# A change to a kernel

A Trainium2 kernel in raw Bass. Each change is traced through the code before it is run; then its result is given, and at the end why.

## The inputs

From the reference program:

~~~python
kernel_name = 'mk_conv_attn_hybrid_d2_conv_nchw128_c48a10'
~~~

The reference program's inputs, by name, type and shape:

~~~text
x: float32 [4, 128, 64, 64]
L0_conv_norm_w: float32 [128]
L0_conv_norm_b: float32 [128]
L0_conv_Wq: float32 [128, 128]
L0_conv_bq: float32 [128]
L0_conv_Wk: float32 [128, 128]
L0_conv_bk: float32 [128]
L0_conv_Wv: float32 [128, 128]
L0_conv_bv: float32 [128]
L0_conv_Wo: float32 [128, 128]
L0_conv_bo: float32 [128]
L1_attn_W_kv: float32 [2048, 128]
L1_attn_q_proj: float32 [8, 128]
L1_ffn_router_w: float32 [128, 8]
L1_ffn_router_b: float32 [8]
L1_ffn_expert_w: float32 [8, 128, 128]
L1_ffn_expert_b: float32 [8, 128]
~~~

## The kernel

This version passes the check below. Parts that the changes do not touch are left out, as marked.

~~~python
# ... lines 1 to 3 stand in the diff
F32 = mybir.dt.float32
F32R = mybir.dt.float32r
ALU = mybir.AluOpType
ACT = mybir.ActivationFunctionType
AX = mybir.AxisListType
ds = bass.ds
C = 128
# ... lines 11 to 17 stand in the diff
    QT = QB // C
    NB = N // QB
    KT = N // C
    CK = N // BANK
    GT = BANK // C
# ... lines 23 to 28 stand in the diff
    LEAD = KT + 4
    QRING = 3
    x_v = x.rearrange("b c h w -> b c (h w)")
    with ExitStack() as ctx:
        def sb(name, shape, dt=F32):
            return ctx.enter_context(nc.sbuf_tensor(name, shape, dt))
# ... lines 35 to 45 stand in the diff
        p_hi, p_lo = sb("p_hi", [C, RING, QB], F32R), sb("p_lo", [C, RING, QB], F32R)
# ... lines 47 to 53 stand in the diff
        bvo = sb("bvo", [C, 1])
        bn = sb("bn", [C, CK, 6])
# ... lines 56 to 59 left out
        epsc = sb("epsc", [C, 1])
# ... lines 61 to 64 left out
        rb_sb = sb("rb_sb", [C, 2, QB])
        inv_d = nc.dram_tensor("inverse_rows", (BLOCKS, C * QT), F32, kind="Internal").ap()
        def psum(name, shape):
# ... lines 68 to 74 stand in the diff
        gn_pe, gn_ln, gn_rs, h_done = sem("gn_pe"), sem("gn_ln"), sem("gn_rs"), sem("h_done")
        kp_pe, k_cp, k_cp32, k_diff, k_h, k_l = (sem(n) for n in ("kp_pe", "k_cp", "k_cp32", "k_diff", "k_h", "k_l"))
        vp_pe, v_h, v_l = sem("vp_pe"), sem("v_h"), sem("v_l")
        q_pe, q_h, q_l = sem("q_pe"), sem("q_h"), sem("q_l")
        m_pe, m_max, nm_done, sh_done = sem("m_pe"), sem("m_max"), sem("nm_done"), sem("sh_done")
        s_pe, exp_done, hi_done, lo_done, sum_done, pv_pe = (
            sem(n) for n in ("s_pe", "exp_done", "hi_done", "lo_done", "sum_done", "pv_pe"))
        den_pe, inv_done, inv_out, on_done, t_done = (
            sem(n) for n in ("den_pe", "inv_done", "inv_out", "on_done", "t_done"))
        rb_in = [sem(f"rb_in{i}") for i in range(2)]
        BN = CK + 3
        block = ctx.enter_context(nc.Block())
        def after(eng, s, count):
            if count > 0:
                eng.wait_ge(s, count)
# ... lines 90 to 108 left out
        def _(sp):
# ... lines 110 to 115 left out
            for b in range(B):
                if b + 1 < B:
                    sp.wait_ge(x_in, 32 * (b + 1))
                    after(sp, t_out, 16 * b * NB)
                    for c in range(2):
                        sp.dma_start(xb[:, (b + 1) % 2, c * N // 2:(c + 1) * N // 2],
# ... lines 122 to 127 stand in the diff
                    after(sp, on_done, n - 1)
# ... lines 129 to 135 stand in the diff
            nc.gpsimd.memset(gavg[:], float(GROUPS) / C).then_inc(const_a, 1)
            nc.gpsimd.memset(epsc[:], EPS).then_inc(const_b, 1)
            nc.gpsimd.memset(ones[:], 1.0).then_inc(const_b, 1)
# ... lines 139 to 158 left out
            def difference(c):
# ... lines 160 to 165 left out
                nc.gpsimd.tensor_tensor(kd[:, second], k32[:, c % 2, HALF:BANK], k32[:, c % 2, 0:HALF],
                                        ALU.subtract).then_inc(k_diff, 1)
            for c in range(CK):
                difference(c)
# ... lines 170 to 175 stand in the diff
                if g < TILES and wrapped(g, GT + 2) is not None:
                    key_low(*wrapped(g, GT + 2))
        @block.tensor
        def _(pe):
# ... lines 180 to 185 left out
            def project_q(n):
# ... lines 187 to 193 left out
                if n >= 2 and n % NB == 0:
                    pe.wait_ge(k_diff, (n // NB) * CK + 5)
                if n % NB == NB - 1:
                    after(pe, gn_step, (n // NB + 1) * 4 + 2 if n // NB + 1 < B else 0)
                if n >= 2 and n % NB == 1:
# ... lines 199 to 204 stand in the diff
                pe.wait_ge(h_done, b * CK + c + 1)
                if b == 0:
                    after(pe, k_cp32, c - 1)
                    dst = om_ps[:, c % 2, :]
# ... lines 209 to 218 left out
            def project_v(b, c):
# ... lines 220 to 223 left out
                else:
# ... lines 225 to 229 left out
                    if c >= 7:
                        pe.wait_ge(inv_done, n + 1)
                for i in range(GT):
# ... lines 233 to 238 stand in the diff
                if c == 0:
# ... lines 240 to 273 left out
            def denominators(n):
                pe.wait_ge(sum_done, (n + 1) * KT)
                pe.wait_ge(q_l, min(n + 3, BLOCKS))
                if n % NB == NB - 1 and n + 1 < BLOCKS:
                    pe.wait_ge(v_l, (n // NB + 1) * CK + 7)
# ... lines 279 to 284 stand in the diff
            pe.wait_ge(w_in, 160)
            pe.wait_ge(const_b, 5)
            pe.transpose(om_ps[:, 0, 0:C], wv[:], ident[:]).then_inc(wt_pe, 1)
# ... lines 288 to 300 left out
            for g in range(TILES + LAG):
# ... lines 302 to 308 left out
                if g < TILES:
# ... lines 310 to 313 left out
                    if wrapped(g, 2 * GT) is not None:
                        project_v(*wrapped(g, 2 * GT))
                    if n and t == den_slot(i):
# ... lines 317 to 322 stand in the diff
        @block.scalar
        def _(act):
# ... lines 325 to 358 left out
            def high(g):
                act.wait_ge(exp_done, g + 1)
                after(act, pv_pe, g - RING + 1)
                nc.scalar.copy(p_hi[:, g % RING, :], pf[:, g % RING, :]).then_inc(hi_done, 1)
# ... lines 363 to 367 left out
            def normalise(b, c):
                act.wait_ge(gn_step, b * 4 + 4)
                if b:
# ... lines 371 to 376 stand in the diff
            act.wait_ge(wp_pe, 1)
            nc.scalar.copy(wvo[:], om_ps[:, 0, 0:C]).then_inc(wp_cp, 1)
# ... lines 379 to 389 left out
            for g in range(TILES + 1):
# ... lines 391 to 395 left out
                if g < TILES:
# ... lines 397 to 402 left out
                    if g and wrapped(g - 1, 2 * GT) is not None:
                        high_v(*wrapped(g - 1, 2 * GT))
                    if t == q_slot(i) + 1 and n + 2 < BLOCKS:
# ... lines 406 to 411 stand in the diff
                        if t >= KT - CK:
                            normalise(b + 1, t - (KT - CK))
        @block.vector
        def _(dve):
# ... lines 416 to 498 left out
            def scale_shift(b):
                dve.wait_ge(gn_rs, b + 1)
                nc.vector.tensor_tensor(ga[:], gst[:, 5:6], gnw, ALU.mult).then_inc(gn_tmp, 1)
                dve.wait_ge(gn_tmp, b * 2 + 2)
# ... lines 503 to 508 stand in the diff
            channel_moments(0)
# ... lines 510 to 521 left out
            for g in range(TILES + 1):
# ... lines 523 to 527 left out
                if g < TILES:
# ... lines 529 to 532 left out
                    if g and wrapped(g - 1, 2 * GT) is not None:
                        low_v(*wrapped(g - 1, 2 * GT))
                    if n and t == den_slot(i) + 1:
# ... lines 536 to 541 stand in the diff
                        moments(b + 1, 2 * (i - 1) + t // 20)
                    if i == NB - 3 and b + 1 < B:
# ... lines 544 to 547 left out
                        if t == 15:
# ... lines 549 to 555 stand in the diff
    E = router_w.shape[1]
    TOK = BANK
    SUPERS = N // TOK
    NBLK = B * SUPERS
    TT = TOK // C
    QUAD = 32
# ... lines 562 to 564 left out
    NP, NV, NX = 8, 9, 7
    HALF = HEADS // 2
    YP = HEADS + 1
    GATE = 22
    FAR = 1.0e30
# ... lines 570 to 576 stand in the diff
        def psum(name, shape):
# ... lines 578 to 601 stand in the diff
        sk = sb("sk", [C, HEADS, TOK])
        bq = sb("bq", [C, 3, HALF, TOK])
# ... lines 604 to 608 left out
        v_r, rs_r = sb("v_r", [C, TOK]), sb("rs_r", [C, TOK])
# ... lines 610 to 612 left out
        top1, top2, place1, place2, share, gap = (sb(n, [C, GRP]) for n in ("top1", "top2", "place1", "place2", "share", "gap"))
# ... lines 614 to 621 stand in the diff
        g_ps = psum("g_ps", [C, 2, BANK])
        mo_ps = psum("mo_ps", [C, BANK])
        st_ps = psum("st_ps", [C, BANK])
        tp_in = [sem(f"tp_in{i}") for i in range(NP)]
        tv_in = [sem(f"tv_in{i}") for i in range(NV)]
# ... lines 627 to 636 stand in the diff
        k_pe, k_act, s_pe = sem("k_pe"), sem("k_act"), sem("s_pe")
        m_dve, d_dve, e_act, u_dve, ri_dve, b_dve = (
            sem(n) for n in ("m_dve", "d_dve", "e_act", "u_dve", "ri_dve", "b_dve"))
# ... lines 640 to 647 left out
        def after(eng, s, count):
            if count > 0:
                eng.wait_ge(s, count)
# ... lines 651 to 669 left out
        def _(sp):
# ... lines 671 to 676 stand in the diff
                if i >= NV:
                    sp.wait_ge(t_out[i % NV], 16 * (i // NV))
                sp.dma_start(tv[:, i % NV, :], t_dram[:, b * N + s * TOK:b * N + (s + 1) * TOK]).then_inc(tv_in[i % NV], 16)
            def store(i):
                s, b, cols = place(i)
# ... lines 682 to 693 stand in the diff
                sp.wait_ge(b_dve, s + 1)
                for g in range(4):
                    sp.dma_start(rows_d[s, :, g, :], b_r[QUAD * g:QUAD * g + 2 * B, :]).then_inc(rows_out, 16)
            def weight_spread(i, j):
# ... lines 698 to 727 stand in the diff
                    store(f - 1)
# ... lines 729 to 744 left out
            for r in range(NV):
# ... lines 746 to 771 stand in the diff
            def low(i):
# ... lines 773 to 775 left out
            def add_head(v, h):
# ... lines 777 to 785 left out
                if h == HALF - 1 or h == HEADS - 1:
                    s, b, cols = place(v)
                    lo = h - (HALF - 1)
# ... lines 789 to 795 stand in the diff
                    if stage(k + 1) and h == 1:
# ... lines 797 to 802 left out
        def _(pe):
# ... lines 804 to 822 stand in the diff
                    mm = pe.matmul(st_ps[QUAD * b:QUAD * (b + 1), :], ez[:], sq[:, b, :], start=False, stop=True)
                mm.then_inc(lg_pe, 1)
            def turn_logits(s):
                pe.wait_ge(lg_act, s + 1)
                for c in range(TT):
                    mm = pe.transpose(st_ps[:, c * C:(c + 1) * C], l_sb[:, c * C:(c + 1) * C], ident[:])
# ... lines 829 to 844 left out
            def value(v, h):
# ... lines 846 to 848 left out
                project(v_ps[:, h % 2, :], h, 1, v).then_inc(v_pe, 1)
            def row_sums(k, half):
                s, b, cols = place(k)
# ... lines 852 to 857 stand in the diff
                    mm = pe.matmul(row_ps[QUAD * g:QUAD * (g + 1), :], qz[:, h, 7 - r:7 - r + QUAD], sk[:, h, :],
                                   start=(b == 0 and half == 0), stop=(b == B - 1 and half == 1))
# ... lines 860 to 868 left out
            def expert_bias(f):
                s, b, cols = place(f)
                after(pe, out_dve, f)
                pe.matmul(mo_ps[:], eb_hi[:, b, :], gt[:, s % 2, :], start=True, stop=False)
                pe.matmul(mo_ps[:], eb_lo[:, b, :], gt[:, s % 2, :], start=False, stop=False)
# ... lines 874 to 899 stand in the diff
                    if stage(f) and h == 0:
# ... lines 901 to 925 left out
        @block.scalar
# ... lines 927 to 944 stand in the diff
                after(act, v_pe, (i - NX + 1) * HEADS)
                nc.scalar.copy(xh[:, i % NX, :], xf[:]).then_inc(xh_act, 1)
# ... lines 947 to 952 left out
            def old_weight(v, h):
                q = 2 * v + h // HALF
                act.wait_ge(b_in[q % 3], 16 * (q // 3 + 1))
                after(act, y_pool, (v - 1) * YP + (HALF if h < HALF else YP))
                nc.scalar.activation(ay[:, h, :], bq[:, q % 3, h % HALF, :], ACT.Identity, bias=ones[:],
# ... lines 958 to 964 stand in the diff
                nc.scalar.copy(l_sb[:], st_ps[:]).then_inc(lg_act, 1)
# ... lines 966 to 968 left out
            def gate_scale(s):
                act.wait_ge(var2_dve, s + 1)
                after(act, gate, GATE * s)
                nc.scalar.activation(rst2[:], var2[:], ACT.Ln, bias=epsc[:]).then_inc(ln2_act, 1)
                act.wait_ge(ln2_act, s + 1)
                nc.scalar.activation(rst2[:], rst2[:], ACT.Exp, scale=-0.5).then_inc(rst2_act, 1)
# ... lines 975 to 1002 stand in the diff
                    if stage(v):
# ... lines 1004 to 1034 left out
                    if norm2_at(j, 2) is not None and h == 4:
                        s = norm2_at(j, 2)
                        act.wait_ge(gate, GATE * s + 15)
                        nc.scalar.activation(share[:], gap[:], ACT.Tanh, scale=0.5).then_inc(th_act, 1)
                    if norm2_at(j, 2) is not None and h == 7:
                        hold_gates(norm2_at(j, 2))
# ... lines 1041 to 1050 stand in the diff
                after(dve, d_dve, s)
                nc.vector.tensor_tensor_scan(m_r[:], row_ps[:], zeros[:], LOWEST if s == 0 else m_r[:, TOK - 1:TOK],
                                             ALU.max, ALU.add).then_inc(m_dve, 1)
# ... lines 1054 to 1097 left out
            def token_variance(s):
                x = turned()
                dve.wait_ge(msq2_act, s + 1)
                nc.vector.tensor_tensor(var2[:].unsqueeze(2), x[:, :, E + 1:E + 2], msq2[:].unsqueeze(2),
                                        ALU.subtract).then_inc(gate, 1)
                dve.wait_ge(gate, GATE * s + 1)
                nc.vector.tensor_scalar(var2[:], var2[:], 0.0, None, ALU.max).then_inc(var2_dve, 1)
            def gates(s, slot):
# ... lines 1106 to 1150 left out
                if slot == 6:
                    ready(20)
                    hi, lo = g32[:, :, 0:16], g32[:, :, 16:32]
# ... lines 1154 to 1177 stand in the diff
            for b in range(B):
                rows = slice(QUAD * b, QUAD * (b + 1))
                nc.vector.tensor_copy(eb_hi[rows, b, :], ebf[rows, :]).then_inc(cst0, 1)
            dve.wait_ge(cst0, 1 + B)
            for b in range(B):
# ... lines 1183 to 1189 stand in the diff
                v, f = j - V_LAG, j - F_LAG
# ... lines 1191 to 1222 left out
def hybrid_layers(nc, x, norm_w, norm_b, Wq, bq, Wk, bk, Wv, bv, Wo, bo, W_kv, q_proj, router_w, router_b,
# ... lines 1224 to 1231 stand in the diff
_OUTS = [((4, 128, 64, 64), 'float32')]
# ... lines 1233 to 1243 left out
    for i, (shape, dtype) in enumerate(_OUTS):
# ... lines 1245 to 1250 left out
~~~

## The check

Each version is built for the chip and then run in the instruction-level simulator with its race detector on. The run must end, and the outputs must be finite and agree with the reference within bounds. A version can fail by a data race, a semaphore race, a deadlock, NaN or inf, wrong values, a read of memory that it has not written, or a refusal by the build. The simulator fills memory that was never written with NaN and refuses most reads of bytes that still belong to an earlier tile. The race detector takes semaphore waits and drains, with what follows from them, as order. Queue order serves between TensorE's matmuls and transposes, except in the row-tile case below; on another engine it does not order a compute instruction's write after an earlier compute instruction's read, whatever the distance. It also counts as data races, when nothing orders them, two engines on one PSUM bank and 32-partition quadrant, reads included; two matmuls from different row tiles of one tiling mode into one bank and quadrant; and two Pool instructions in which different Q7 cores both read or both write the same 16 partitions, the cores being counted from each operand's start partition. A wait on an engine's compute instruction covers its earlier compute instructions. Most reads of SBUF or PSUM bytes last written under another tensor's name are refused, padding included.

## Change 1, to the kernel above

~~~diff
--- before.py
+++ after.py
@@ -1,3 +1,4 @@
+from collections import namedtuple
 from contextlib import ExitStack
 import concourse.bass as bass
 from concourse import mybir
@@ -11,7 +12,9 @@
 BANK = 512
 GROUPS = 32
 EPS = 1e-5
-def softmax_attention(nc, x, norm_w, norm_b, Wq, bq, Wk, bk, Wv, bv, Wo, bo, t_dram):
+Both = namedtuple("Both", "tp rb ident w_hi w_lo ew rwz mc")
+def softmax_attention(nc, x, norm_w, norm_b, Wq, bq, Wk, bk, Wv, bv, Wo, bo, W_kv, router_w, expert_w, t_dram, rs_d,
+                      both, tok_out):
     B, _, H, W = x.shape
     N = H * W
     QB = BANK
@@ -23,6 +26,11 @@
     BLOCKS = B * NB
     TILES = BLOCKS * KT
     HALF = 2 * C
+    QUAD = 32
+    E = router_w.shape[1]
+    HEADS = W_kv.shape[0] // (2 * C)
+    W_AT, E_AT, L_AT = BLOCKS - 6, BLOCKS - 5, BLOCKS - 2
+    W_SLOTS = (5, 10, 15, 26)
     SCALE = float(C) ** -0.5
     LAG = 3
     RING = 4
@@ -35,11 +43,10 @@
         def sem(name):
             return ctx.enter_context(nc.semaphore(name))
         xb = sb("xb", [C, 2, N])
-        hn = sb("hn", [C, N])
+        hn, k32 = both.tp[:].rearrange("p a n -> p (a n)"), both.rb
         kp = sb("kp", [C, N], F32R)
         kd = sb("kd", [C, N])
         kd_hi, kd_lo = sb("kd_hi", [C, N], F32R), sb("kd_lo", [C, N], F32R)
-        k32 = sb("k32", [C, 2, BANK])
         v_hi, v_lo = sb("v_hi", [C, KT, C], F32R), sb("v_lo", [C, KT, C], F32R)
         q_hi, q_lo = sb("q_hi", [C, QRING, QB], F32R), sb("q_lo", [C, QRING, QB], F32R)
         pf = sb("pf", [C, RING, QB])
@@ -47,7 +54,13 @@
         shift = sb("shift", [C, 2, QB], F32R)
         wq, wk, wv, wo = (sb(n, [C, C]) for n in ("wq", "wk", "wv", "wo"))
         wvo, wvT = sb("wvo", [C, C]), sb("wvT", [C, C])
-        ident, gavg = sb("ident", [C, C]), sb("gavg", [C, C])
+        ident, gavg, center = both.ident, sb("gavg", [C, C]), sb("center", [C, C])
+        w_hi, w_lo = (w[:].rearrange("p h w c -> p (h w c)") for w in (both.w_hi, both.w_lo))
+        ew, rwz, mc = both.ew[:].rearrange("p e c -> p (e c)"), both.rwz, both.mc
+        rw, wsum = sb("rw", [C, router_w.shape[1]]), sb("wsum", [C, 2 * HEADS])
+        wkv = kd[:, 0:4 * BANK].rearrange("p (x c) -> p x c", c=C)
+        ewf, lsq = kd[:, 4 * BANK:6 * BANK], kd[:, 0:4 * BANK].rearrange("p (b n) -> p b n", n=BANK)
+        v_r, rs_r = kd[:, 4 * BANK:5 * BANK], kd[:, 5 * BANK:6 * BANK]
         ones, ones_r = sb("ones0", [C, C]), sb("ones_r", [C, C], F32R)
         cols = sb("cols", [C, 6])
         gnw, gnb, bqc, bkc, bvc, boc = (cols[:, i:i + 1] for i in range(6))
@@ -68,7 +81,13 @@
             return ctx.enter_context(nc.psum_tensor(name, shape, F32))
         s_ps, m_ps, om_ps = psum("s_ps", [C, 2, BANK]), psum("m_ps", [C, 2, BANK]), psum("om_ps", [C, 2, BANK])
         sum_ps, pj_ps = psum("sum_ps", [C, BANK]), psum("pj_ps", [C, BANK])
-        w_in, x_in, t_out = sem("w_in"), sem("x_in"), sem("t_out")
+        w_in, x_in, t_out = sem("w_in"), sem("x_in"), tok_out
+        wkv_in, tp_in, rs_out, rb2_in = sem("wkv_in0"), sem("tp_in_first"), sem("rs_out0"), sem("rb_in_first")
+        cst, ctr, wsum_done, wc_done, wt_pe2, wt_hi, wt_lo = (
+            sem(n) for n in ("cst", "ctr", "wsum_done", "wc_done", "wt_pe2", "wt_hi0", "wt_lo0"))
+        ec_pe, ec_act, sqa_act, mean_pe, m2_act, sqmean_pe, diff_dve, var_dve, ln_act, rs_act = (
+            sem(n + "_0") for n in ("ec_pe", "ec_act", "sqa_act", "mean_pe", "m2_act", "sqmean_pe", "diff_dve", "var_dve",
+                                    "ln_act", "rs_act"))
         const_a, const_b = sem("const_a"), sem("const_b")
         wt_pe, wt_cp, wp_pe, wp_cp = sem("wt_pe"), sem("wt_cp"), sem("wp_pe"), sem("wp_cp")
         bn_done, gn_step, gn_tmp = sem("bn_done"), sem("gn_step"), sem("gn_tmp")
@@ -122,6 +141,24 @@
                                      x_v[b + 1, :, c * N // 2:(c + 1) * N // 2]).then_inc(x_in, 16)
                 for i in range(NB):
                     n = b * NB + i
+                    if n == W_AT - 1:
+                        sp.wait_ge(k_l, B * CK)
+                        sp.dma_start(wkv, W_kv.rearrange("(h d two) c -> d h two c", h=HEADS, two=2)).then_inc(wkv_in, 16)
+                        sp.dma_start(ewf.rearrange("p (e c) -> p e c", c=C), expert_w.rearrange("e c d -> c e d")).then_inc(wkv_in, 16)
+                        sp.dma_start(rw[:], router_w).then_inc(wkv_in, 16)
+                    if n == L_AT - 1:
+                        sp.wait_ge(q_pe, BLOCKS)
+                        sp.wait_ge(t_out, 16 * n)
+                        for m in range(2 * B):
+                            u, a = divmod(m, B)
+                            sp.dma_start(both.tp[:, m, :], t_dram[:, a * N + u * QB:a * N + (u + 1) * QB]).then_inc(tp_in, 16)
+                    if n == L_AT:
+                        sp.wait_ge(rs_act, 1)
+                        for a in range(B):
+                            sp.dma_start(rs_d[0, a:a + 1, :], rs_r[QUAD * a:QUAD * a + 1, :]).then_inc(rs_out, 16)
+                        sp.wait_ge(rs_out, 16 * B)
+                        for a in range(2):
+                            sp.dma_start(both.rb[:, a, :], rs_d[0, a:a + 1, :].to_broadcast([C, QB])).then_inc(rb2_in, 16)
                     sp.wait_ge(inv_done, n + 1)
                     sp.dma_start(inv_d[n].rearrange("(p i) -> p i", i=QT), rinv[:, n % 2, :]).then_inc(inv_out, 16)
                     sp.wait_ge(inv_out, 16 * (n + 1))
@@ -129,7 +166,8 @@
                     sp.dma_start(rb_sb[:, n % 2, :], inv_d[n:n + 1, :].to_broadcast([C, QB])).then_inc(rb_in[n % 2], 16)
                     sp.wait_ge(t_done, n + 1)
                     sp.dma_start(t_dram[:, n * QB:(n + 1) * QB], xb[:, b % 2, i * QB:(i + 1) * QB]).then_inc(t_out, 16)
-            sp.wait_ge(t_out, 16 * BLOCKS)
+            sp.wait_ge(tp_in, 16 * 2 * B)
+            sp.wait_ge(rb2_in, 32)
         @block.gpsimd
         def _(pool):
             nc.gpsimd.memset(ident[:], 0.0).then_inc(const_a, 1)
@@ -170,6 +208,8 @@
                 if c:
                     key_low(0, c - 1)
             key_low(0, CK - 1)
+            nc.gpsimd.memset(mc[:], 1.0 / C).then_inc(cst, 1)
+            nc.gpsimd.memset(rwz[:], 0.0).then_inc(cst, 1)
             for g in range(TILES + 1):
                 if g >= 1:
                     low(g - 1)
@@ -199,6 +239,10 @@
                     pe.wait_ge(v_l, (n // NB) * CK + 4)
                 if n >= 2 and n % NB == 2:
                     pe.wait_ge(v_l, (n // NB) * CK + (CK if n > NB else 6))
+                if n == W_AT + 2:
+                    pe.wait_ge(wt_lo, 3)
+                if n == E_AT + 2:
+                    pe.wait_ge(ec_act, 3)
                 s = n % NB
                 pe.matmul(pj_ps[:], wq[:], hn[:, s * QB:(s + 1) * QB], start=True, stop=True).then_inc(q_pe, 1)
             def project_k(b, c):
@@ -233,6 +277,41 @@
                     kt = c * GT + i
                     mm = pe.matmul(pj_ps[:, i * C:(i + 1) * C], hn[:, kt * C:(kt + 1) * C], wvo[:], start=True, stop=True)
                 mm.then_inc(vp_pe, 1)
+            def turn_weights(g):
+                pe.wait_ge(wc_done, g + 1)
+                if g == 0:
+                    pe.wait_ge(inv_done, W_AT)
+                elif g < 3:
+                    pe.wait_ge(wt_lo, g)
+                else:
+                    pe.wait_ge(q_l, W_AT + 3)
+                for i in range(GT):
+                    mm = pe.transpose(pj_ps[:, i * C:(i + 1) * C], wkv[:, g * GT + i, :], ident[:])
+                mm.then_inc(wt_pe2, 1)
+            def center_experts(g):
+                pe.wait_ge(ctr, 1)
+                pe.wait_ge(wkv_in, 48)
+                if g == 0:
+                    pe.wait_ge(inv_done, E_AT)
+                else:
+                    pe.wait_ge(ec_act, g)
+                if g < 2:
+                    pe.matmul(pj_ps[:], center[:], ewf[:, g * BANK:(g + 1) * BANK], start=True, stop=True).then_inc(ec_pe, 1)
+                else:
+                    pe.matmul(pj_ps[:, 0:E], center[:], rw[:], start=True, stop=True).then_inc(ec_pe, 1)
+            def token_means():
+                pe.wait_ge(tp_in, 16 * 2 * B)
+                pe.wait_ge(cst, 2)
+                pe.wait_ge(inv_done, L_AT)
+                for a in range(B):
+                    mm = pe.matmul(pj_ps[QUAD * a:QUAD * (a + 1), :], mc[:], both.tp[:, a, :], start=True, stop=True)
+                mm.then_inc(mean_pe, 1)
+            def token_square_means():
+                pe.wait_ge(m2_act, 1)
+                pe.wait_ge(sqa_act, B)
+                for a in range(B):
+                    mm = pe.matmul(pj_ps[QUAD * a:QUAD * (a + 1), :], mc[:], lsq[:, a, :], start=True, stop=True)
+                mm.then_inc(sqmean_pe, 1)
             def row_scores(j):
                 n, c, b, i = at(j)
                 chunk, sub = divmod(c, QT)
@@ -279,6 +358,10 @@
                 elif n % NB == NB - 2 and n // NB + 1 < B:
                     pe.wait_ge(k_diff, (n // NB + 2) * CK)
                 after(pe, inv_done, n)
+                if n == W_AT:
+                    pe.wait_ge(wt_lo, 4)
+                if n == L_AT:
+                    pe.wait_ge(diff_dve, 1)
                 for i in range(QT):
                     mm = pe.matmul(pj_ps[:, i:i + 1], den[:, i * C:(i + 1) * C], ones[:, 0:1], start=True, stop=True)
                 mm.then_inc(den_pe, 1)
@@ -317,6 +400,14 @@
                         denominators(n - 1)
                     if t == q_slot(i) and n + 2 < BLOCKS:
                         project_q(n + 2)
+                    if n == W_AT and t - 2 in W_SLOTS:
+                        turn_weights(W_SLOTS.index(t - 2))
+                    if n == E_AT and t in (6, 9, 12):
+                        center_experts(t // 3 - 2)
+                    if n == L_AT and t == 5:
+                        token_means()
+                    if n == L_AT and t == 9:
+                        token_square_means()
                     if i == NB - 3 and t == 12 and b + 1 < B:
                         group_means(b + 1)
             denominators(BLOCKS - 1)
@@ -371,6 +462,31 @@
                     act.wait_ge(q_pe, b * NB)
                 nc.scalar.activation(hn[:, c * BANK:(c + 1) * BANK], xb[:, b % 2, c * BANK:(c + 1) * BANK], ACT.Identity,
                                      bias=gb[:], scale=ga[:]).then_inc(h_done, 1)
+            def high_weights(g):
+                act.wait_ge(wt_pe2, g + 1)
+                nc.scalar.copy(w_hi[:, g * BANK:(g + 1) * BANK], pj_ps[:]).then_inc(wt_hi, 1)
+            def hold_experts(g):
+                act.wait_ge(ec_pe, g + 1)
+                if g < 2:
+                    nc.scalar.copy(ew[:, g * BANK:(g + 1) * BANK], pj_ps[:]).then_inc(ec_act, 1)
+                else:
+                    act.wait_ge(cst, 2)
+                    nc.scalar.copy(rwz[:, 0:E], pj_ps[:, 0:E]).then_inc(ec_act, 1)
+            def square_tokens(a):
+                act.wait_ge(tp_in, 16 * 2 * B)
+                act.wait_ge(wt_pe2, 4)
+                nc.scalar.activation(lsq[:, a, :], both.tp[:, a, :], ACT.Square).then_inc(sqa_act, 1)
+            def square_of_means():
+                act.wait_ge(mean_pe, 1)
+                act.wait_ge(ec_pe, 2)
+                nc.scalar.activation(v_r, pj_ps[:], ACT.Square).then_inc(m2_act, 1)
+            def token_scale(part):
+                if part == 0:
+                    act.wait_ge(var_dve, 1)
+                    nc.scalar.activation(rs_r, v_r, ACT.Ln, bias=epsc[:]).then_inc(ln_act, 1)
+                else:
+                    act.wait_ge(ln_act, 1)
+                    nc.scalar.activation(rs_r, rs_r, ACT.Exp, scale=-0.5).then_inc(rs_act, 1)
             nc.scalar.preload_act_table_set("natural_log_exp_and_others")
             act.wait_ge(wt_pe, 1)
             nc.scalar.copy(wvT[:], om_ps[:, 0, 0:C]).then_inc(wt_cp, 1)
@@ -406,6 +522,16 @@
                         high_q(n + 2)
                     if t == 29 and n + 1 < BLOCKS:
                         shifts(n + 1)
+                    if n == W_AT and t - 3 in W_SLOTS:
+                        high_weights(W_SLOTS.index(t - 3))
+                    if n == E_AT and t in (7, 10, 13):
+                        hold_experts(t // 3 - 2)
+                    if n == L_AT and 4 <= t < 4 + B:
+                        square_tokens(t - 4)
+                    if n == L_AT and t == 8:
+                        square_of_means()
+                    if n == L_AT and t in (13, 15):
+                        token_scale(t // 15)
                     if i == NB - 3 and b + 1 < B:
                         if t == 14:
                             group_scale(b + 1)
@@ -503,6 +629,25 @@
                 nc.vector.tensor_tensor(gtmp[:], gst[:, 0:1], ga[:], ALU.mult).then_inc(bn_done, 1)
                 dve.wait_ge(bn_done, b * BN + BN)
                 nc.vector.tensor_tensor(gb[:], gnb, gtmp[:], ALU.subtract).then_inc(gn_step, 1)
+            def weight_sums(g):
+                dve.wait_ge(wkv_in, 48)
+                nc.vector.tensor_reduce(wsum[:, g * GT:(g + 1) * GT], wkv[:, g * GT:(g + 1) * GT, :], AX.X,
+                                        ALU.add).then_inc(wsum_done, 1)
+            def center_weights(g):
+                dve.wait_ge(wsum_done, g + 1)
+                part = wkv[:, g * GT:(g + 1) * GT, :]
+                nc.vector.scalar_tensor_tensor(out=part, in0=wsum[:, g * GT:(g + 1) * GT].unsqueeze(2).to_broadcast([C, GT, C]),
+                                               scalar=-1.0 / C, in1=part, op0=ALU.mult, op1=ALU.add).then_inc(wc_done, 1)
+            def low_weights(g):
+                dve.wait_ge(wt_hi, g + 1)
+                cols = slice(g * BANK, (g + 1) * BANK)
+                nc.vector.tensor_tensor(w_lo[:, cols], pj_ps[:], w_hi[:, cols].bitcast(F32), ALU.subtract).then_inc(wt_lo, 1)
+            def token_variance():
+                dve.wait_ge(sqmean_pe, 1)
+                dve.wait_ge(m2_act, 1)
+                nc.vector.tensor_tensor(v_r, pj_ps[:], v_r, ALU.subtract).then_inc(diff_dve, 1)
+                dve.wait_ge(diff_dve, 1)
+                nc.vector.tensor_scalar(v_r, v_r, 0.0, None, ALU.max).then_inc(var_dve, 1)
             dve.wait_ge(x_in, 32)
             for c in range(CK):
                 moments(0, c)
@@ -536,6 +681,16 @@
                         inverse(n - 1)
                     if n and t == 10:
                         finish(n - 1)
+                    if n == W_AT and t in W_SLOTS:
+                        weight_sums(W_SLOTS.index(t))
+                    if n == W_AT and t - 1 in W_SLOTS:
+                        center_weights(W_SLOTS.index(t - 1))
+                    if n == W_AT and t - 4 in W_SLOTS:
+                        low_weights(W_SLOTS.index(t - 4))
+                    if n == E_AT and t == 4:
+                        nc.vector.tensor_scalar(center[:], ident[:], -1.0 / C, None, ALU.add).then_inc(ctr, 1)
+                    if n == L_AT and t == 11:
+                        token_variance()
                     if t == q_slot(i) + 2 and n + 2 < BLOCKS:
                         low_q(n + 2)
                     if 1 <= i <= 4 and b + 1 < B and t in (12, 20):
@@ -549,7 +704,7 @@
                             scale_shift(b + 1)
             inverse(BLOCKS - 1)
             finish(BLOCKS - 1)
-def scan_attention_and_experts(nc, t_dram, W_kv, q_proj, router_w, router_b, expert_w, expert_b, out):
+def scan_attention_and_experts(nc, t_dram, rs_d, both, tok_out, q_proj, router_w, router_b, expert_b, out):
     B, _, H, W = out.shape
     N = H * W
     HEADS = q_proj.shape[0]
@@ -570,7 +725,6 @@
     LOWEST = -3.0e38
     out_v = out.rearrange("b c h w -> b c (h w)")
     rows_d = nc.dram_tensor("weight_rows", (SUPERS, B * 2, HALF, TOK), F32, kind="Internal").ap()
-    rs_d = nc.dram_tensor("norm_rows", (SUPERS, B, TOK), F32, kind="Internal").ap()
     with ExitStack() as ctx:
         def sb(name, shape, dt=F32):
             return ctx.enter_context(nc.sbuf_tensor(name, shape, dt))
@@ -578,24 +732,19 @@
             return ctx.enter_context(nc.psum_tensor(name, shape, F32))
         def sem(name):
             return ctx.enter_context(nc.semaphore(name))
-        w_hi, w_lo = sb("w_hi", [C, HEADS, 2, C], F32R), sb("w_lo", [C, HEADS, 2, C], F32R)
-        ew = sb("ew", [C, E, C])
+        w_hi, w_lo, ew, tp, rb = both.w_hi, both.w_lo, both.ew, both.tp, both.rb
+        rwz, mc, ident = both.rwz, both.mc, both.ident
         ebf = sb("ebf", [C, C])
         eb_hi, eb_lo = sb("eb_hi", [C, B, C], F32R), sb("eb_lo", [C, B, C], F32R)
         qcol = sb("qcol", [C, HEADS])
         qz = sb("qz", [C, HEADS, QUAD + 7])
-        rw = sb("rw", [C, E])
-        rwz, ez, mc = sb("rwz", [C, QUAD]), sb("ez", [C, QUAD]), sb("mc", [C, QUAD])
+        ez = sb("ez", [C, QUAD])
         rbias = sb("rbias", [C, E])
-        ident, center = sb("ident1", [C, C]), sb("center", [C, C])
         sel = sb("sel", [C, B, E], F32R)
         late = sb("late", [C, E])
         zeros = sb("zeros", [C, TOK])
         epsc, ones = sb("epsc1", [C, 1]), sb("ones", [C, 1])
-        wsum = sb("wsum", [C, 2 * HEADS])
-        tp = sb("tp", [C, NP, TOK])
         tv = sb("tv", [C, NV, TOK])
-        rb = sb("rb", [C, 2, TOK])
         xf = sb("xf", [C, TOK])
         xh, xl = sb("xh", [C, NX, TOK], F32R), sb("xl", [C, NX, TOK], F32R)
         sq = sb("sq", [C, B, TOK])
@@ -614,8 +763,6 @@
         pick1, pick2 = sb("pick1", [C, GRP, E]), sb("pick2", [C, GRP, E])
         g32 = sb("g32", [C, GRP, QUAD])
         gt = sb("gt", [C, 2, TOK], F32R)
-        wkv = bq[:, 0, :, :].rearrange("p h n -> p (h n)").rearrange("p (x c) -> p x c", c=C)
-        ewf = bq[:, 1, 0:2, :].rearrange("p h n -> p (h n)")
         v_ps = psum("v_ps", [C, 2, BANK])
         k_ps = psum("k_ps", [C, BANK])
         row_ps = psum("row_ps", [C, BANK])
@@ -627,10 +774,8 @@
         t_out = [sem(f"t_out{i}") for i in range(NV)]
         b_in = [sem(f"b_in{i}") for i in range(3)]
         rb_in = [sem(f"rb_in{i}") for i in range(2)]
-        wkv_in, ew_in, w_in, rows_out, rs_out = (sem(n) for n in ("wkv_in", "ew_in", "w_in", "rows_out", "rs_out"))
+        w_in, rows_out, rs_out = (sem(n) for n in ("w_in", "rows_out", "rs_out"))
         cst0, cst1, cst2, cst3 = (sem(n) for n in ("cst0", "cst1", "cst2", "cst3"))
-        wc_dve, wt_pe, wt_hi, wt_lo = (sem(n) for n in ("wc_dve", "wt_pe", "wt_hi", "wt_lo"))
-        ec_pe, ec_act = sem("ec_pe"), sem("ec_act")
         sqa_act, mean_pe, m2_act, sqmean_pe, diff_dve, var_dve, ln_act, rs_act = (
             sem(n) for n in ("sqa_act", "mean_pe", "m2_act", "sqmean_pe", "diff_dve", "var_dve", "ln_act", "rs_act"))
         xf_pool, xh_act, xl_pool = sem("xf_pool"), sem("xh_act"), sem("xl_pool")
@@ -671,6 +816,8 @@
             def load_p(i):
                 s, b, cols = place(i)
                 after(sp, xf_pool, i - NP + 1)
+                if i == NBLK - 1:
+                    sp.wait_ge(tok_out, 16 * NBLK)
                 sp.dma_start(tp[:, i % NP, :], t_dram[:, b * N + s * TOK:b * N + (s + 1) * TOK]).then_inc(tp_in[i % NP], 16)
             def load_v(i):
                 s, b, cols = place(i)
@@ -682,12 +829,12 @@
                 sp.wait_ge(out_dve, i + 1)
                 sp.dma_start(out_v[b, :, cols], tv[:, i % NV, :]).then_inc(t_out[i % NV], 16)
             def norm_rows(s):
-                sp.wait_ge(rs_act, s + 1)
+                sp.wait_ge(rs_act, s)
                 for b in range(B):
                     sp.dma_start(rs_d[s, b:b + 1, :], rs_r[QUAD * b:QUAD * b + 1, :]).then_inc(rs_out, 16)
             def norm_spread(i):
                 s, b, cols = place(i)
-                sp.wait_ge(rs_out, 16 * B * (s + 1))
+                after(sp, rs_out, 16 * B * s)
                 after(sp, xf_pool, i - 1)
                 sp.dma_start(rb[:, i % 2, :], rs_d[s, b:b + 1, :].to_broadcast([C, TOK])).then_inc(rb_in[i % 2], 16)
             def weight_rows(s):
@@ -698,30 +845,17 @@
                 s, b, cols = place(i)
                 q = 2 * i + j
                 sp.wait_ge(rows_out, 64 * (s + 1))
-                if q < 3:
-                    sp.wait_ge(wt_pe, HALF)
-                    sp.wait_ge(ec_pe, 2)
-                else:
+                if q >= 3:
                     sp.wait_ge(z_dve, HALF * (q - 2))
                     sp.wait_ge(a_act, HALF * (q - 2))
                 src = rows_d[s, 2 * b + j:2 * b + j + 1, :, :].rearrange("o g n -> o (g n)")
                 sp.dma_start(bq[:, q % 3, :, :].rearrange("p g n -> p (g n)"),
                              src.to_broadcast([C, HALF * TOK])).then_inc(b_in[q % 3], 16)
-            for i in range(B):
-                load_p(i)
-            sp.dma_start(wkv, W_kv.rearrange("(h d two) c -> d h two c", h=HEADS, two=2)).then_inc(wkv_in, 16)
-            sp.dma_start(ewf.rearrange("p (e c) -> p e c", c=C), expert_w.rearrange("e c d -> c e d")).then_inc(ew_in, 16)
             sp.dma_start(qcol[:], q_proj.rearrange("h d -> d h"), allow_slow_non_contiguous=True).then_inc(w_in, 16)
-            sp.dma_start(rw[:], router_w).then_inc(w_in, 16)
             sp.dma_start(rbias[:], router_b.rearrange("(o e) -> o e", o=1).to_broadcast([C, E])).then_inc(w_in, 16)
             sp.wait_ge(cst0, 1)
             for r in range(8):
                 sp.dma_start(ebf[16 * r + E:16 * r + 2 * E, :], expert_b).then_inc(w_in, 16)
-            for i in range(B, NP):
-                load_p(i)
-            norm_rows(0)
-            norm_spread(0)
-            norm_spread(1)
             for j in range(STEPS + 1):
                 k, v, f = j, j - V_LAG, j - F_LAG
                 if stage(f - 1):
@@ -746,26 +880,9 @@
                 sp.wait_ge(t_out[r], 16 * len(range(r, NBLK, NV)))
         @block.gpsimd
         def _(pool):
-            nc.gpsimd.memset(ebf[:], 0.0).then_inc(cst0, 1)
-            nc.gpsimd.memset(mc[:], 1.0 / C).then_inc(cst1, 1)
-            nc.gpsimd.memset(epsc[:], EPS).then_inc(cst1, 1)
-            nc.gpsimd.memset(ident[:], 0.0).then_inc(cst1, 1)
-            nc.gpsimd.memset(late[:], 1.0).then_inc(cst1, 1)
-            nc.gpsimd.memset(ones[:], 1.0).then_inc(cst1, 1)
-            pool.wait_ge(cst1, 5)
-            nc.gpsimd.affine_select(out=ident[:], in_=ident[:], compare_op=ALU.not_equal, fill=1.0, base=0,
-                                    pattern=[[-1, C]], channel_multiplier=1).then_inc(cst2, 1)
-            for e in range(E):
-                nc.gpsimd.memset(late[:, e:e + 1], float(E - e))
-            nc.gpsimd.memset(zeros[:], 0.0).then_inc(cst2, 1)
-            nc.gpsimd.memset(qz[:], 0.0).then_inc(cst2, 1)
-            nc.gpsimd.memset(rwz[:], 0.0).then_inc(cst2, 1)
-            nc.gpsimd.memset(ez[:], 0.0).then_inc(cst2, 1)
-            nc.gpsimd.memset(eb_hi[:].bitcast(F32), 0.0).then_inc(cst2, 1)
-            nc.gpsimd.memset(eb_lo[:].bitcast(F32), 0.0).then_inc(cst2, 1)
             def scaled(i):
-                pool.wait_ge(tp_in[i % NP], 16 * (i // NP + 1))
-                pool.wait_ge(rb_in[i % 2], 16 * (i // 2 + 1))
+                after(pool, tp_in[i % NP], 16 * (i // NP))
+                after(pool, rb_in[i % 2], 16 * (i // 2))
                 after(pool, xh_act, i)
                 after(pool, xl_pool, i)
                 nc.gpsimd.tensor_tensor(xf[:], tp[:, i % NP, :], rb[:, i % 2, :], ALU.mult).then_inc(xf_pool, 1)
@@ -789,7 +906,19 @@
                     nc.gpsimd.tensor_copy(carry[:, b, lo:h + 1],
                                           ay[:, lo:h + 1, TOK - 1:TOK].rearrange("p h o -> p (h o)")).then_inc(y_pool, 1)
             scaled(0)
+            nc.gpsimd.memset(ebf[:], 0.0).then_inc(cst0, 1)
             low(0)
+            nc.gpsimd.memset(epsc[:], EPS).then_inc(cst1, 1)
+            nc.gpsimd.memset(late[:], 1.0).then_inc(cst1, 1)
+            nc.gpsimd.memset(ones[:], 1.0).then_inc(cst1, 1)
+            pool.wait_ge(cst1, 3)
+            for e in range(E):
+                nc.gpsimd.memset(late[:, e:e + 1], float(E - e))
+            nc.gpsimd.memset(zeros[:], 0.0).then_inc(cst2, 1)
+            nc.gpsimd.memset(qz[:], 0.0).then_inc(cst2, 1)
+            nc.gpsimd.memset(ez[:], 0.0).then_inc(cst2, 1)
+            nc.gpsimd.memset(eb_hi[:].bitcast(F32), 0.0).then_inc(cst2, 1)
+            nc.gpsimd.memset(eb_lo[:].bitcast(F32), 0.0).then_inc(cst2, 1)
             for j in range(STEPS):
                 k, v = j, j - V_LAG
                 for h in range(HEADS):
@@ -804,19 +933,21 @@
             def mean(s):
                 for b in range(B):
                     i = s * B + b
-                    pe.wait_ge(tp_in[i % NP], 16 * (i // NP + 1))
+                    after(pe, tp_in[i % NP], 16 * (i // NP))
                     mm = pe.matmul(st_ps[QUAD * b:QUAD * (b + 1), :], mc[:], tp[:, i % NP, :], start=True, stop=True)
                 mm.then_inc(mean_pe, 1)
             def square_mean(s):
-                pe.wait_ge(m2_act, s + 1)
-                pe.wait_ge(sqa_act, B * (s + 1))
+                pe.wait_ge(m2_act, s)
+                pe.wait_ge(sqa_act, B * s)
                 for b in range(B):
                     mm = pe.matmul(st_ps[QUAD * b:QUAD * (b + 1), :], mc[:], sq[:, b, :], start=True, stop=True)
                 mm.then_inc(sqmean_pe, 1)
             def logits(s):
                 pe.wait_ge(sqb_act, B * (s + 1))
                 pe.wait_ge(t2_dve, B * (s + 1))
-                after(pe, var_dve, min(s + 4, SUPERS))
+                pe.wait_ge(var_dve, min(s + 3, SUPERS - 1))
+                if s == 0:
+                    pe.wait_ge(cst3, 5)
                 for b in range(B):
                     pe.matmul(st_ps[QUAD * b:QUAD * (b + 1), :], rwz[:], tv[:, (s * B + b) % NV, :], start=True, stop=False)
                 for b in range(B):
@@ -852,6 +983,8 @@
                 pe.wait_ge(k_act, k * HEADS + HALF * (half + 1))
                 if b == 0 and half == 0:
                     after(pe, d_dve, s)
+                if k == 0 and half == 0:
+                    pe.wait_ge(cst3, 1)
                 for g in range(4):
                     h = HALF * half + g
                     r = half + 2 * b
@@ -874,26 +1007,6 @@
             def expert(f, e):
                 pe.wait_ge(xg_dve, f * E + e + 1)
                 pe.matmul(mo_ps[:], ew[:, e, :], xg[:, e % 3, :], start=False, stop=(e == E - 1)).then_inc(x_pe, 1)
-            pe.wait_ge(cst1, 5)
-            mean(0)
-            square_mean(0)
-            pe.wait_ge(cst2, 7)
-            pe.wait_ge(wc_dve, 3)
-            for g in range(HALF):
-                dst = v_ps if g < 2 else g_ps
-                for i in range(TT):
-                    mm = pe.transpose(dst[:, g % 2, i * C:(i + 1) * C], wkv[:, g * TT + i, :], ident[:])
-                mm.then_inc(wt_pe, 1)
-            pe.wait_ge(ew_in, 16)
-            pe.wait_ge(w_in, 16 * 11)
-            pe.wait_ge(cst3, 1)
-            pe.matmul(k_ps[:], center[:], ewf[:, 0:BANK], start=True, stop=True).then_inc(ec_pe, 1)
-            pe.matmul(mo_ps[:], center[:], ewf[:, BANK:2 * BANK], start=True, stop=True).then_inc(ec_pe, 1)
-            pe.wait_ge(var_dve, 1)
-            pe.matmul(st_ps[:, 0:E], center[:], rw[:], start=True, stop=True).then_inc(ec_pe, 1)
-            pe.wait_ge(wt_lo, HALF)
-            pe.wait_ge(ec_act, 3)
-            pe.wait_ge(cst3, 6)
             for j in range(STEPS):
                 k, v, f = j, j - V_LAG, j - F_LAG
                 for h in range(HEADS):
@@ -927,18 +1040,20 @@
         def _(act):
             def square_in(s, b):
                 i = s * B + b
-                act.wait_ge(tp_in[i % NP], 16 * (i // NP + 1))
+                after(act, tp_in[i % NP], 16 * (i // NP))
                 after(act, lg_pe, min(s - 3, SUPERS))
                 nc.scalar.activation(sq[:, b, :], tp[:, i % NP, :], ACT.Square).then_inc(sqa_act, 1)
             def square_of_mean(s):
-                act.wait_ge(mean_pe, s + 1)
-                after(act, var_dve, s)
+                act.wait_ge(mean_pe, s)
+                after(act, var_dve, s - 1)
                 nc.scalar.activation(v_r[:], st_ps[:], ACT.Square).then_inc(m2_act, 1)
             def norm_scale(s):
-                act.wait_ge(var_dve, s + 1)
-                after(act, rs_out, 16 * B * s)
+                act.wait_ge(var_dve, s)
+                after(act, rs_out, 16 * B * (s - 1))
+                if s == 1:
+                    act.wait_ge(cst1, 3)
                 nc.scalar.activation(rs_r[:], v_r[:], ACT.Ln, bias=epsc[:]).then_inc(ln_act, 1)
-                act.wait_ge(ln_act, s + 1)
+                act.wait_ge(ln_act, s)
                 nc.scalar.activation(rs_r[:], rs_r[:], ACT.Exp, scale=-0.5).then_inc(rs_act, 1)
             def high(i):
                 act.wait_ge(xf_pool, i + 1)
@@ -958,7 +1073,7 @@
                                      scale=-1.0).then_inc(a_act, 1)
             def square_out(s, b):
                 act.wait_ge(t2_dve, s * B + b + 1)
-                act.wait_ge(sqmean_pe, min(s + 4, SUPERS))
+                act.wait_ge(sqmean_pe, min(s + 3, SUPERS - 1))
                 nc.scalar.activation(sq[:, b, :], tv[:, (s * B + b) % NV, :], ACT.Square).then_inc(sqb_act, 1)
             def hold_logits(s):
                 act.wait_ge(lg_pe, s + 1)
@@ -975,28 +1090,8 @@
             def hold_gates(s):
                 act.wait_ge(gt_pe, s + 1)
                 nc.scalar.copy(gt[:, s % 2, :], st_ps[:]).then_inc(gt_act, 1)
-            nc.scalar.preload_act_table_set("natural_log_exp_and_others")
-            act.wait_ge(cst1, 5)
-            for b in range(B):
-                square_in(0, b)
-            square_of_mean(0)
-            norm_scale(0)
             nc.scalar.preload_act_table_set("silu_and_others")
-            for g in range(HALF):
-                act.wait_ge(wt_pe, g + 1)
-                src = v_ps if g < 2 else g_ps
-                nc.scalar.copy(w_hi[:].rearrange("p h w c -> p (h w c)")[:, g * BANK:(g + 1) * BANK],
-                               src[:, g % 2, :]).then_inc(wt_hi, 1)
-                if g == 1:
-                    high(0)
-            ewv = ew[:].rearrange("p e c -> p (e c)")
-            act.wait_ge(ec_pe, 1)
-            nc.scalar.copy(ewv[:, 0:BANK], k_ps[:]).then_inc(ec_act, 1)
-            act.wait_ge(ec_pe, 2)
-            nc.scalar.copy(ewv[:, BANK:2 * BANK], mo_ps[:]).then_inc(ec_act, 1)
-            act.wait_ge(ec_pe, 3)
-            act.wait_ge(cst2, 7)
-            nc.scalar.copy(rwz[:, 0:E], st_ps[:, 0:E]).then_inc(ec_act, 1)
+            high(0)
             for j in range(STEPS):
                 k, v, f = j, j - V_LAG, j - F_LAG
                 for h in range(HEADS):
@@ -1041,10 +1136,10 @@
         @block.vector
         def _(dve):
             def variance(s):
-                dve.wait_ge(sqmean_pe, s + 1)
-                dve.wait_ge(m2_act, s + 1)
+                dve.wait_ge(sqmean_pe, s)
+                dve.wait_ge(m2_act, s)
                 nc.vector.tensor_tensor(v_r[:], st_ps[:], v_r[:], ALU.subtract).then_inc(diff_dve, 1)
-                dve.wait_ge(diff_dve, s + 1)
+                dve.wait_ge(diff_dve, s)
                 nc.vector.tensor_scalar(v_r[:], v_r[:], 0.0, None, ALU.max).then_inc(var_dve, 1)
             def maxima(s):
                 dve.wait_ge(s_pe, s + 1)
@@ -1154,24 +1249,8 @@
                     nc.vector.tensor_copy(hi.bitcast(F32R), x[:, :, 0:2 * E]).then_inc(gate, 1)
                     ready(21)
                     nc.vector.tensor_tensor(lo, x[:, :, 0:2 * E], hi, ALU.subtract).then_inc(gate, 1)
-            dve.wait_ge(wkv_in, 16)
-            nc.vector.tensor_reduce(wsum[:], wkv, AX.X, ALU.add).then_inc(wc_dve, 1)
-            dve.wait_ge(wc_dve, 1)
-            nc.vector.tensor_scalar(wsum[:], wsum[:], -1.0 / C, None, ALU.mult).then_inc(wc_dve, 1)
-            dve.wait_ge(wc_dve, 2)
-            nc.vector.tensor_tensor(wkv, wkv, wsum[:].unsqueeze(2).to_broadcast([C, 2 * HEADS, C]),
-                                    ALU.add).then_inc(wc_dve, 1)
-            dve.wait_ge(cst2, 7)
-            nc.vector.tensor_scalar(center[:], ident[:], -1.0 / C, None, ALU.add).then_inc(cst3, 1)
-            variance(0)
-            for g in range(HALF):
-                dve.wait_ge(wt_hi, g + 1)
-                cols = slice(g * BANK, (g + 1) * BANK)
-                src = v_ps if g < 2 else g_ps
-                nc.vector.tensor_tensor(w_lo[:].rearrange("p h w c -> p (h w c)")[:, cols], src[:, g % 2, :],
-                                        w_hi[:].rearrange("p h w c -> p (h w c)")[:, cols].bitcast(F32),
-                                        ALU.subtract).then_inc(wt_lo, 1)
-            dve.wait_ge(w_in, 16 * 11)
+            dve.wait_ge(cst2, 5)
+            dve.wait_ge(w_in, 16 * 10)
             nc.vector.tensor_copy(qz[:, :, 7:8].rearrange("p h o -> p (h o)"), qcol[:]).then_inc(cst3, 1)
             idv = ident[:].rearrange("p (b two x) -> p b two x", b=B, two=2)
             nc.vector.tensor_tensor(sel[:], idv[:, :, 0, 0:E], idv[:, :, 1, 0:E], ALU.add).then_inc(cst3, 1)
@@ -1183,7 +1262,6 @@
                 rows = slice(QUAD * b, QUAD * (b + 1))
                 mm = nc.vector.tensor_tensor(eb_lo[rows, b, :], ebf[rows, :], eb_hi[rows, b, :].bitcast(F32), ALU.subtract)
             mm.then_inc(cst3, 1)
-            dve.wait_ge(ec_act, 3)
             nc.vector.tensor_copy(rwz[:, E:E + 1], mc[:, 0:1]).then_inc(cst3, 1)
             nc.vector.tensor_copy(ez[:, E + 1:E + 2], mc[:, 0:1]).then_inc(cst3, 1)
             for j in range(STEPS + 1):
@@ -1224,8 +1302,18 @@
                   expert_w, expert_b, out):
     B, _, H, W = x.shape
     t_dram = nc.dram_tensor("tokens", (C, B * H * W), F32, kind="Internal").ap()
-    softmax_attention(nc, x, norm_w, norm_b, Wq, bq, Wk, bk, Wv, bv, Wo, bo, t_dram)
-    scan_attention_and_experts(nc, t_dram, W_kv, q_proj, router_w, router_b, expert_w, expert_b, out)
+    rs_d = nc.dram_tensor("norm_rows", (H * W // BANK, B, BANK), F32, kind="Internal").ap()
+    with ExitStack() as ctx:
+        def sb(name, shape, dt=F32):
+            return ctx.enter_context(nc.sbuf_tensor(name, shape, dt))
+        heads, experts = q_proj.shape[0], router_w.shape[1]
+        both = Both(tp=sb("tp", [C, 8, BANK]), rb=sb("rb", [C, 2, BANK]), ident=sb("ident", [C, C]),
+                    w_hi=sb("w_hi", [C, heads, 2, C], F32R), w_lo=sb("w_lo", [C, heads, 2, C], F32R),
+                    ew=sb("ew", [C, experts, C]), rwz=sb("rwz", [C, 32]), mc=sb("mc", [C, 32]))
+        tok_out = ctx.enter_context(nc.semaphore("tok_out"))
+        softmax_attention(nc, x, norm_w, norm_b, Wq, bq, Wk, bk, Wv, bv, Wo, bo, W_kv, router_w, expert_w, t_dram, rs_d,
+                          both, tok_out)
+        scan_attention_and_experts(nc, t_dram, rs_d, both, tok_out, q_proj, router_w, router_b, expert_b, out)
 _INS = ['x', 'L0_conv_norm_w', 'L0_conv_norm_b', 'L0_conv_Wq', 'L0_conv_bq', 'L0_conv_Wk', 'L0_conv_bk',
         'L0_conv_Wv', 'L0_conv_bv', 'L0_conv_Wo', 'L0_conv_bo', 'L1_attn_W_kv', 'L1_attn_q_proj',
         'L1_ffn_router_w', 'L1_ffn_router_b', 'L1_ffn_expert_w', 'L1_ffn_expert_b']
~~~

### Trace

1. The diff in order.
- Imports and signature: `Both` tuple; `t_dram`, `rs_d`, `both` and `tok_out` are passed in.
- Constants: with B=4, NB=8, BLOCKS=32: W_AT=26, E_AT=27, L_AT=30.
- Buffers: `hn` aliases `both.tp`, `k32` aliases `both.rb`; `wkv`, `ewf`, `lsq`, `v_r`, `rs_r` are slices of `kd`.
- Semaphores: `t_out = tok_out`, plus `wkv_in0`, `tp_in_first` and others.
- SP: weight loads at n=25, eight token loads at n=29, norm rows and spreads at n=30; the final `t_out` wait is replaced.
- Pool: memsets of `mc`, `rwz`.
- PE/ACT/DVE: weight turning, expert centering and first norm statistics in bank `pj_ps`.
- Second function: preamble removed, counts shifted down, a `tok_out` wait in `load_p(31)`.
- Caller: outer stack with the `both` tensors, `rs_d`, `tok_out`.

2. Can the DMA into `wkv`/`ewf` overwrite live `kd`? SP waits `k_l, B * CK` = 32. `key_low` is on Pool and is the last Pool use of each `kd` chunk. That wait covers earlier Pool differences, including their `k32` reads. Closed. Sizes: 16*128=2048=4*BANK, ewf 1024, total 3072 ≤ 4096.

3. `pj_ps` in block 26. g=0 waits `inv_done, 26`, so the inverse of denominators(25) has read the bank. g=1, g=2 wait `wt_lo` 1, 2. project_q(28) waits `wt_lo, 3`; g=3 waits `q_l, 29`, which is q 0..28; denominators(26) waits `wt_lo, 4`. ACT reads before DVE because `low_weights` waits `wt_hi`. The slot functions are left out; the waits fit a den slot no later than 5 and a q slot between 19 and 26. Whether they hold is not printed, but the constants are consistent with it.

4. `center_weights` writes `part` in place: in0 is `wsum` broadcast to [C,4,C], an immediate scalar, in1 = out. All operands are SBUF and start at partition 0. It waits `wsum_done`, and PE waits `wc_done`. Legal and ordered.

5. Block 27: center_experts waits `inv_done, 27`, then `ec_act` 1, 2; project_q(29) waits `ec_act, 3`. `rwz` is written by ACT after `cst, 2`. Closed.

6. Token loads at n=29: `q_pe, 32` means every read of `hn` by PE is done, K and V projections being earlier on PE. `t_out, 16 * 29` is reached only when stores 0..28 are complete, since exactly 29 were issued. The blocks read are a*8+u with u in 0..1, at most 25. Closed.

7. Block 30 statistics. `lsq` overwrites `wkv` after `wt_pe2, 4`; `v_r` overwrites `ewf` after `ec_pe, 2`. The square means overwrite `pj_ps` after `m2_act, 1`; denominators(30) waits `diff_dve, 1`. SP at n=30 waits `rs_act, 1`, which arrives in block 30 and does not depend on SP's later work. No cycle. `rb` loads follow `rs_out, 64`. Closed.

8. Second-function counts. cst2: zeros, qz, ez, eb_hi, eb_lo = 5. w_in: 2+8 = 10. cst3: qz, sel, eb_lo, rwz, ez = 5. For i=8, `tp_in` needs 16; for i=2, `rb_in[0]` needs 16; norm_spread at s=1 needs `rs_out` 64. `var_dve` at s=0 needs 3 under the new numbering. All match the removed first use.

9. What orders the last token stores? Each is `sp.dma_start(t_dram[:, n * QB:...], xb[:, b % 2, ...]).then_inc(t_out, 16)`. The old end, `sp.wait_ge(t_out, 16 * BLOCKS)`, is replaced by waits on `tp_in` 128 and `rb2_in` 32. The last `t_out` wait in the first function is 16*29. Store 31 can therefore be in flight when the block ends. `inv_out` and `rb_in` waits concern other DMAs, all issued before store 31. The Trainium skill's DMA page says two DMAs through one engine are not ordered and that only the completion semaphore at its full count means landed.

10. RAW on `t_dram`: with block index b*8+s and i = 4s+b, block 31 is i=31, block 30 is i=27, block 29 is i=23. Only `if i == NBLK - 1: sp.wait_ge(tok_out, 16 * NBLK)` waits on `tok_out`. load_p(23) and load_p(27) read blocks 29 and 30 with no `tok_out` wait. `after(sp, xf_pool, i - NP + 1)` concerns Pool's use of `tp`. Issue order on SP is no completion order, but SP's `inv_out` waits at n=30 and n=31 are on 128-partition DMAs issued after stores 29 and 30, and each engine's increment lands after its earlier writes, so these pairs are ordered.

11. WAR on SBUF: `xb` belongs to the first function's stack and is released while store 31 may still read it. If both functions allocate upward from the same base after the `both` tensors, `xb` spans 0..32768 bytes. Its slot 1 columns for blocks 29, 30, 31 are 26624..28672, ..30720, ..32768. In the second function: ebf 512, eb_hi and eb_lo 2048 each, qcol 32, qz 8*39*4=1248, ez 128, rbias 32, sel 128, late 32, zeros 2048, two columns of 4: about 8264. tv adds 18432, giving 26696. `xf` then lies at about 26696..28744 and `xh` slot 0 at 28744..30792, slot 1 to 32840. Padding moves this little.

12. So Pool's first new instruction, `scaled(0)`, writes `xf` over bytes that stores 29 and 30 read, and `high(0)` writes `xh` slot 0 over bytes of stores 30 and 31. Does anything order `high(0)` after store 31? `scaled(0)` has `after(..., 0)` for every wait, which emits none. The first `tok_out` wait is at load_p(31), far later. An engine drain at the end of the block would wait for the engine, and the DMA page says data completion is known by the semaphore. Whether the block's end also waits for DMA queues is not shown; the moved `tok_out` and its late wait imply the stores are expected to be in flight.

13. Weighing. The new statistics and weight path are ordered. The removed full wait leaves store 31 unordered against reuse of `xb`'s space. The reuse is met at the second function's opening writes. A block end that drained DMAs would rescue it. The forecast is a data race between an in-flight token store reading `xb` and the first writes of the second function.

Verdict before the run: it fails with a data race (chance of passing: 27 in 100).

### Result

The version was refused by the build.

~~~text
AssertionError: ran out of SBUF while allocating tensor shift (dt.float32r[128, 2, 512]); need 4096B, have 3168B (base=226176, top=229344)
  line 1335, in kernel: hybrid_layers(nc, *args)
  line 1314, in hybrid_layers: softmax_attention(nc, x, norm_w, norm_b, Wq, bq, Wk, bk, Wv, bv, Wo, bo, W_kv, router_w, expert_w, t_dram, rs_d,
  line 54, in softmax_attention: shift = sb("shift", [C, 2, QB], F32R)
  line 42, in sb: return ctx.enter_context(nc.sbuf_tensor(name, shape, dt))
~~~

## Why change 1 failed

Another version passed the same check. Against the failing version (the hunks that bear on the fault; 8 others are left out):

~~~diff
--- before.py
+++ after.py
@@ -12,7 +12,7 @@
 BANK = 512
 GROUPS = 32
 EPS = 1e-5
-Both = namedtuple("Both", "tp rb ident w_hi w_lo ew rwz mc")
+Both = namedtuple("Both", "tp rb ident w ew rwz mc")
 def softmax_attention(nc, x, norm_w, norm_b, Wq, bq, Wk, bk, Wv, bv, Wo, bo, W_kv, router_w, expert_w, t_dram, rs_d,
                       both, tok_out):
     B, _, H, W = x.shape
@@ -44,7 +44,6 @@
             return ctx.enter_context(nc.semaphore(name))
         xb = sb("xb", [C, 2, N])
         hn, k32 = both.tp[:].rearrange("p a n -> p (a n)"), both.rb
-        kp = sb("kp", [C, N], F32R)
         kd = sb("kd", [C, N])
         kd_hi, kd_lo = sb("kd_hi", [C, N], F32R), sb("kd_lo", [C, N], F32R)
         v_hi, v_lo = sb("v_hi", [C, KT, C], F32R), sb("v_lo", [C, KT, C], F32R)
@@ -55,12 +54,12 @@
         wq, wk, wv, wo = (sb(n, [C, C]) for n in ("wq", "wk", "wv", "wo"))
         wvo, wvT = sb("wvo", [C, C]), sb("wvT", [C, C])
         ident, gavg, center = both.ident, sb("gavg", [C, C]), sb("center", [C, C])
-        w_hi, w_lo = (w[:].rearrange("p h w c -> p (h w c)") for w in (both.w_hi, both.w_lo))
+        kp, w_hi, w_lo = both.w, both.w[:, 0:4 * BANK], both.w[:, 4 * BANK:8 * BANK]
         ew, rwz, mc = both.ew[:].rearrange("p e c -> p (e c)"), both.rwz, both.mc
         rw, wsum = sb("rw", [C, router_w.shape[1]]), sb("wsum", [C, 2 * HEADS])
         wkv = kd[:, 0:4 * BANK].rearrange("p (x c) -> p x c", c=C)
-        ewf, lsq = kd[:, 4 * BANK:6 * BANK], kd[:, 0:4 * BANK].rearrange("p (b n) -> p b n", n=BANK)
-        v_r, rs_r = kd[:, 4 * BANK:5 * BANK], kd[:, 5 * BANK:6 * BANK]
+        ewf, lsq = kd[:, 4 * BANK:6 * BANK], xb[:, 0, 0:4 * BANK].rearrange("p (b n) -> p b n", n=BANK)
+        v_r, rs_r = kd[:, 6 * BANK:7 * BANK], kd[:, 7 * BANK:8 * BANK]
         ones, ones_r = sb("ones0", [C, C]), sb("ones_r", [C, C], F32R)
         cols = sb("cols", [C, 6])
         gnw, gnb, bqc, bkc, bvc, boc = (cols[:, i:i + 1] for i in range(6))
@@ -168,6 +167,7 @@
                     sp.dma_start(t_dram[:, n * QB:(n + 1) * QB], xb[:, b % 2, i * QB:(i + 1) * QB]).then_inc(t_out, 16)
             sp.wait_ge(tp_in, 16 * 2 * B)
             sp.wait_ge(rb2_in, 32)
+            sp.wait_ge(t_out, 16 * BLOCKS)
         @block.gpsimd
         def _(pool):
             nc.gpsimd.memset(ident[:], 0.0).then_inc(const_a, 1)
@@ -464,6 +460,7 @@
                                      bias=gb[:], scale=ga[:]).then_inc(h_done, 1)
             def high_weights(g):
                 act.wait_ge(wt_pe2, g + 1)
+                act.wait_ge(m_pe, TILES)
                 nc.scalar.copy(w_hi[:, g * BANK:(g + 1) * BANK], pj_ps[:]).then_inc(wt_hi, 1)
             def hold_experts(g):
                 act.wait_ge(ec_pe, g + 1)
@@ -732,7 +728,8 @@
             return ctx.enter_context(nc.psum_tensor(name, shape, F32))
         def sem(name):
             return ctx.enter_context(nc.semaphore(name))
-        w_hi, w_lo, ew, tp, rb = both.w_hi, both.w_lo, both.ew, both.tp, both.rb
+        w_hi, w_lo = (both.w[:, 4 * BANK * k:4 * BANK * (k + 1)].rearrange("p (h w c) -> p h w c", h=HEADS, w=2) for k in range(2))
+        ew, tp, rb = both.ew, both.tp, both.rb
         rwz, mc, ident = both.rwz, both.mc, both.ident
         ebf = sb("ebf", [C, C])
         eb_hi, eb_lo = sb("eb_hi", [C, B, C], F32R), sb("eb_lo", [C, B, C], F32R)
@@ -816,8 +813,6 @@
             def load_p(i):
                 s, b, cols = place(i)
                 after(sp, xf_pool, i - NP + 1)
-                if i == NBLK - 1:
-                    sp.wait_ge(tok_out, 16 * NBLK)
                 sp.dma_start(tp[:, i % NP, :], t_dram[:, b * N + s * TOK:b * N + (s + 1) * TOK]).then_inc(tp_in[i % NP], 16)
             def load_v(i):
                 s, b, cols = place(i)
@@ -1306,9 +1301,9 @@
     with ExitStack() as ctx:
         def sb(name, shape, dt=F32):
             return ctx.enter_context(nc.sbuf_tensor(name, shape, dt))
-        heads, experts = q_proj.shape[0], router_w.shape[1]
+        experts = router_w.shape[1]
         both = Both(tp=sb("tp", [C, 8, BANK]), rb=sb("rb", [C, 2, BANK]), ident=sb("ident", [C, C]),
-                    w_hi=sb("w_hi", [C, heads, 2, C], F32R), w_lo=sb("w_lo", [C, heads, 2, C], F32R),
+                    w=sb("w_both", [C, H * W], F32R),
                     ew=sb("ew", [C, experts, C]), rwz=sb("rwz", [C, 32]), mc=sb("mc", [C, 32]))
         tok_out = ctx.enter_context(nc.semaphore("tok_out"))
         softmax_attention(nc, x, norm_w, norm_b, Wq, bq, Wk, bk, Wv, bv, Wo, bo, W_kv, router_w, expert_w, t_dram, rs_d,
~~~

The build places every SBUF tensor of `softmax_attention` before any instruction matters, and the shapes no longer fit. With HEADS = 8 and E = 8, the outer `both` tensors take 41728 bytes per partition: `tp` 16384, `rb` 4096, `ident` 512, `w_hi` and `w_lo` 16384 together, `ew` 4096, `rwz` and `mc` 256. They stay allocated through the first function.

Then follow `xb` 32768, `kp` and `kd` 32768, `kd_hi`/`kd_lo` 32768, `v_hi`/`v_lo` 32768, `q_hi`/`q_lo` 12288, `pf` 8192, `p_hi`/`p_lo` 16384. The sum is 209664. The message's base of 226176 is 16512 above that, near the 16 KiB scratch that the Trainium skill's SBUF page subtracts. `shift` needs 4096 and 3168 remain: 928 short.

`tp`, `rb` and `ident` only replaced `hn`, `k32` and the old `ident`. The 20736 new bytes of the outer set are `w_hi`, `w_lo`, `ew`, `rwz` and `mc`.

The repair drops `kp = sb("kp", [C, N], F32R)` and makes `kp, w_hi, w_lo` views of one 16384-byte `w_both`. That is a cure: 16384 bytes disappear, and `act.wait_ge(m_pe, TILES)` holds the weight writes until the score matmuls that it counts are done. The deciding rule is capacity, given by the message and the SBUF page.

On a chip. The build refuses this version, so no program exists and nothing reaches a chip.

The trace in hindsight. No step added up the first function's space. Step 1 listed the outer `both` tensors, and step 11 laid out tensors after them from base 0, but only to compare overlaps. It assumed that both functions fit.

The printed code was enough: `wkv` of 4*BANK columns gives HEADS = 8, and `ewf` of 2*BANK gives E = 8. The tensors through `shift` come to 213760 bytes, above the limit of about 208 KiB even before `wq` or `rb_sb` is counted.

Step 13 therefore ranked a race first in a program that was never built. The race forecast in steps 9 to 12 was neither confirmed nor refuted, because nothing ran: the end-of-block `t_out` wait had been replaced, with only `load_p(31)` waiting later. The passing version does not leave the last token store open. It restores `sp.wait_ge(t_out, 16 * BLOCKS)` at the end of SP's work and drops the `tok_out` wait in `load_p`.

To carry over. When a change moves tensors to an outer scope so that they outlive one function, add the outer set to every tensor of the inner function in bytes per partition, against about 208 KiB, before tracing semaphores.
